# Graph attention, output projection and graph convolution over 1250 nodes

A Trainium2 kernel in raw Bass, and a series of changes to it. Each change is traced through the code, then its result is given.

The kernel runs in stages: node features are projected, edges are counted into `count_T`, twelve attention heads are prepared and evaluated, and their outputs are combined and passed through graph convolution layers. In `attend`, the vector engine writes scores into a ring of four buffers, the scalar engine applies `ACT.Exp`, the vector engine multiplies by the edge counts, and the tensor engine accumulates the weighted features and the sums of the weights in PSUM. Each of the six passes of its loop covers two heads, with `PAIR` = 40 steps per pass and `lift` and `h_in` double-buffered by `q`. The sync engine reloads a buffer once `weight_used` shows that the tensor engine has finished with it. Inside a stage, order between engines comes from explicit semaphore increments and waits.

## The inputs

The reference program's inputs, by name, type and shape:

~~~text
x: float32 [1250, 768]
src: int32 [41250]
dst: int32 [41250]
edge_weight1: float32 [41250, 1]
L0_gnn_W_ah: float32 [768, 768]
L0_gnn_b_ah: float32 [768]
L0_gnn_W0: float32 [768, 768]
L0_gnn_a_src0: float32 [4, 192]
L0_gnn_a_dst0: float32 [4, 192]
L0_gnn_b0: float32 [768]
L0_gnn_W1: float32 [768, 768]
L0_gnn_a_src1: float32 [4, 192]
L0_gnn_a_dst1: float32 [4, 192]
L0_gnn_b1: float32 [768]
L0_gnn_W2: float32 [768, 768]
L0_gnn_a_src2: float32 [4, 192]
L0_gnn_a_dst2: float32 [4, 192]
L0_gnn_b2: float32 [768]
L0_gnn_W_out: float32 [2304, 768]
L0_gnn_b_out: float32 [768]
L1_gnn_W1: float32 [768, 768]
L1_gnn_b1: float32 [768]
L1_gnn_W2: float32 [768, 768]
L1_gnn_b2: float32 [768]
~~~

## The kernel

This version passes the check below. Parts that the changes do not touch are left out, as marked.

~~~python
from contextlib import ExitStack
import concourse.bass as bass
from concourse import mybir
F32 = mybir.dt.float32
F32R = mybir.dt.float32r
BF16 = mybir.dt.bfloat16
F16 = mybir.dt.float16
I32 = mybir.dt.int32
U16 = mybir.dt.uint16
ALU = mybir.AluOpType
ACT = mybir.ActivationFunctionType
AX_X = mybir.AxisListType.X
N = 1250
T = 125
NT = N // T
PAIRS = NT // 2
D = 768
KF = D // 128
LAYERS = 3
HEADS = 4
C = D // HEADS
HALL = LAYERS * HEADS
TERMS = 2 * HALL
PARTS = KF
KO = LAYERS * D // 128
E = 41250
CHUNKS = -(-E // 128)
FULL = E // 128
CROWS = 3
CCOLS = CROWS * 128
PAD_NODE = 2000
CSTEP = 3
HOTS = 4
SW = 417
FAR = 1e30
NO_MAX = -3e38
EXP_CAP = 1e30
SLOPE = 0.2
EXACT = 4096
LN_EPS = 1e-5
HALF = N // 2
GT = NT // 2
RING = 4
# ... lines 44 to 50 left out
class Core:
    def __init__(self, nc, ctx):
        self.nc, self.ctx = nc, ctx
    def sem(self, name):
        return self.ctx.enter_context(self.nc.semaphore(name))
    def dram(self, name, shape, dt=F32):
        return self.nc.dram_tensor(name, shape, dt, kind="Internal").ap()
def split_low(nc, out, whole, high):
    return nc.vector.tensor_tensor(out, whole, high.bitcast(F32), ALU.subtract)
def raw_and_low(nc, mem, name, feature_tiles):
    raw = mem.enter_context(nc.sbuf_tensor(f"{name}_raw", [128, feature_tiles, D], F32))
# ... lines 62 to 64 left out
def nodes_in(nc, k, a):
    with ExitStack() as mem:
        def sb(name, shape, dt=F32):
            return mem.enter_context(nc.sbuf_tensor(name, shape, dt))
# ... lines 69 to 122 left out
        def _(sp):
            load_pair(sp, 0)
            sp.wait_ge(pads_set, 1)
            for which, arr in ((0, a["src"]), (1, a["dst"])):
                rows = arr[0:FULL * 128].rearrange("(r f) -> r f", f=128)
                sp.dma_start(edge_i[:, which, 0:2, :],
                             rows[0:256, :].rearrange("(c p) f -> p c f", p=128)).then_inc(edges_loaded, 16)
                sp.dma_start(edge_i[0:FULL - 256, which, 2, :], rows[256:FULL, :]).then_inc(edges_loaded, 16)
                sp.dma_start(edge_i[FULL - 256:FULL - 255, which, 2, 0:E - FULL * 128],
                             arr[FULL * 128:E].rearrange("(r f) -> r f", r=1)).then_inc(edges_loaded, 16)
            with sp.Fori(1, PAIRS) as i:
                sp.wait_ge(x_turned, i)
                load_pair(sp, i)
            sp.wait_ge(ranges_ready, 1)
            for n in range(3):
                sp.dma_start(k.ranges_row[0:1, n * NT:(n + 1) * NT], ranges_i[:, n:n + 1]).then_inc(ranges_moved, 16)
            sp.wait_ge(ranges_moved, 48)
        @block.gpsimd
        def _(pool):
            nc.gpsimd.memset(edge_i[:, :, :, :], PAD_NODE).then_inc(pads_set, 1)
            nc.gpsimd.memset(k.ident[:, :], 0.0).then_inc(fills, 1)
            pool.wait_ge(fills, 1)
            nc.gpsimd.affine_select(out=k.ident[:, :], in_=k.ident[:, :], compare_op=ALU.not_equal, fill=1.0, base=0,
                                    pattern=[[-1, 128]], channel_multiplier=1).then_inc(consts_ready, 1)
            nc.gpsimd.memset(ones[:, :], 1.0).then_inc(consts_ready, 1)
            nc.gpsimd.iota(k.iota_i[:, :], pattern=[[1, 3 * SW]], base=0, channel_multiplier=0).then_inc(iota_ready, 1)
            nc.gpsimd.iota(tile_lo_i[:, :], pattern=[[0, 1]], base=0, channel_multiplier=T).then_inc(iota_ready, 1)
            nc.gpsimd.memset(k.loop_strip[:, :], 0.0).then_inc(fills, 1)
            pool.wait_ge(fills, 2)
            nc.gpsimd.affine_select(out=k.loop_strip[:, N:N + T], in_=k.loop_strip[:, N:N + T],
                                    compare_op=ALU.not_equal, fill=1.0, base=0, pattern=[[-1, T]],
                                    channel_multiplier=1)
            nc.gpsimd.memset(k.zeros[:, :], 0.0)
            nc.gpsimd.memset(k.far[:, :], FAR)
            nc.gpsimd.memset(k.eps[:, :], LN_EPS)
            nc.gpsimd.memset(k.neg_half[:, :], -0.5)
        @block.vector
        def _(dve):
# ... lines 161 to 175 left out
            for m in range(KF):
                cols = slice(m * 128, (m + 1) * 128)
                dve.wait_ge(wah_hi_ready, m + 1)
                split_low(nc, w_lo[:, :, cols], w_raw[:, :, cols], w_hi[:, :, cols]).then_inc(wah_lo_ready, 1)
            split_x(1)
            dve.wait_ge(edges_loaded, 96)
# ... lines 182 to 222 left out
        def _(pe):
# ... lines 224 to 233 left out
            def multiply(i, first=False):
                pair = bass.ds(2 * T * (i % 2), 2 * T)
                for m in range(KF):
# ... lines 237 to 243 left out
                    for f in range(KF):
                        last = three_passes(nc, summed[:, m, 0:2 * T], (w_hi[:, f, cols], w_lo[:, f, cols]),
                                            (xT_hi[:, f, pair], xT_lo[:, f, pair]), f == 0, f == KF - 1)
                    last.then_inc(x1_summed, 1)
            pe.sem_inc(x1_copied, KF)
            def turn_next_and_multiply(i):
                pe.wait_ge(xT_lo_ready, i + 1)
# ... lines 251 to 272 left out
        def _(act):
            for m in range(KF):
                cols = slice(m * 128, (m + 1) * 128)
                act.dma_start(w_raw[:, :, cols], a["W_ah"].rearrange("(k p) n -> p k n", p=128)[:, :, cols]
                              ).then_inc(weights_loaded[m], 16)
            act.dma_start(bias[:, :], a["b_ah_cols"]).then_inc(bias_loaded, 16)
            def high_x(i):
                hold(act, k.held, x_turned, i + 1)
                nc.scalar.activation(slot(xT_hi, i), turned.rearrange("p b (k n) -> p b k n", k=2), ACT.Copy
                                     ).then_inc(xT_hi_ready, 1)
            high_x(0)
            for m in range(KF):
                cols = slice(m * 128, (m + 1) * 128)
                act.wait_ge(weights_loaded[m], 16)
                nc.scalar.activation(w_hi[:, :, cols], w_raw[:, :, cols], ACT.Copy).then_inc(wah_hi_ready, 1)
            act.wait_ge(bias_loaded, 16)
            def take_x1(i):
                for m in range(KF):
                    if m % 2 == 0:
                        act.wait_ge(x1_summed, i * KF + m + 2)
                    if m == 0:
                        act.wait_ge(x1_lo_ready, i + 1)
                    nc.scalar.activation(x1[:, m, :], summed[:, m, 0:2 * T], ACT.Relu, bias=bias[:, m:m + 1])
                    nc.scalar.activation(k.x1_hi[:, m, bass.ds(2 * T * i, 2 * T)], summed[:, m, 0:2 * T], ACT.Relu,
                                         bias=bias[:, m:m + 1]).then_inc(x1_copied, 1)
            act.sem_inc(x1_lo_ready, 1)
            with act.Fori(0, PAIRS - 1) as i:
                high_x(i + 1)
                take_x1(i)
            take_x1(PAIRS - 1)
def counts(nc, k, a, count_T):
    with ExitStack() as mem:
        def sb(name, shape, dt=F32):
            return mem.enter_context(nc.sbuf_tensor(name, shape, dt))
        src_hot = sb("src_hot", [128, HOTS, CSTEP, 3 * SW], BF16)
        dst_hot = sb("dst_hot", [128, HOTS, CSTEP, T], BF16)
        count_tile = sb("count_tile", [T, 2, 3, SW])
        att = sb("att_spread", [128, 2, D])
        weighted = sb("weighted", [128, 2, 2, D])
        root = sb("root", [T, NT])
# ... lines 313 to 321 left out
        deg_root = k.sem("deg_root")
        layer_loaded = k.sem("layer_loaded")
        weighted_ready = k.sem("weighted_ready")
        weighted_summed = k.sem("weighted_summed")
        most = NT * (CHUNKS // CSTEP + 2)
        GROUPS = ((0, 4, 6), (4, 4, 7), (8, 2, 6))
        block = mem.enter_context(nc.Block())
        def ring_slot(eng, n):
            return eng.snap((n - 1) % HOTS, min_val=0, max_val=HOTS - 1)
        @block.sync
        def _(sp):
            for n, l in enumerate(reversed(range(LAYERS))):
                if n:
                    sp.wait_ge(weighted_ready, KF * n)
                sp.dma_start(k.w_raw[:, :, :], a["W_gat"][l, :, :].rearrange("(k p) n -> p k n", p=128)
                             ).then_inc(layer_loaded, 16)
                sp.dma_start(att[:, :, :], a["att_rows"][l:l + 1, :, :].to_broadcast([128, 2, D])
                             ).then_inc(layer_loaded, 16)
        @block.gpsimd
        def _(pool):
            pool.sem_inc(weighted_summed, 2)
            with pool.Fori(0, LAYERS) as n:
                pool.wait_ge(layer_loaded, 32 * n + 32)
                for f in range(KF):
                    pool.wait_ge(weighted_summed, KF * n + f + 1)
                    nc.gpsimd.tensor_tensor(weighted[:, f % 2, :, :],
                                            k.w_raw[:, f, :].unsqueeze(1).to_broadcast([128, 2, D]), att[:, :, :],
                                            ALU.mult).then_inc(weighted_ready, 1)
        @block.vector
        def _(dve):
            made = nc.vector.alloc_register("made")
            nc.vector.reg_mov(made, 1)
            dve.sem_inc(hots_used, HOTS)
            with dve.Fori(0, NT) as t:
                first = nc.vector.value_load(k.ranges_row[0:1, bass.ds(t, 1)], min_val=0, max_val=CHUNKS)
                end = nc.vector.value_load(k.ranges_row[0:1, bass.ds(t + NT, 1)], min_val=1, max_val=CHUNKS + 1)
                tile_lo = nc.vector.snap(T * t, min_val=0, max_val=N - T)
                with dve.Fori(first, end, CSTEP) as c:
                    n = nc.vector.snap(made, min_val=1, max_val=most)
                    slot = ring_slot(nc.vector, n)
                    dve.wait_ge(hots_used, n)
                    for j in range(CSTEP):
                        nc.vector.tensor_scalar(src_hot[:, bass.ds(slot, 1), j, :].rearrange("p o n -> p (o n)"),
                                                k.iota_h[:, :], k.src_col[:, bass.ds(c + j, 1)], None, ALU.is_equal)
                    nc.vector.tensor_tensor(dst_hot[:, bass.ds(slot, 1), :, :].rearrange("p o c n -> p (o c) n"),
                                            k.iota_h[:, bass.ds(tile_lo, T)].unsqueeze(1).to_broadcast([128, CSTEP, T]),
                                            k.dst_col[:, bass.ds(c, CSTEP)].unsqueeze(2).to_broadcast([128, CSTEP, T]),
                                            ALU.is_equal).then_inc(hots_ready, 1)
                    nc.vector.reg_add(made, made, 1)
            dve.wait_ge(deg_root, 1)
            nc.vector.reciprocal(k.dinv[:, :], root[:, :])
        @block.tensor
        def _(pe):
            pe.sem_inc(counts_copied, 2)
            pe.sem_inc(turned_copied, 3)
            taken = nc.tensor.alloc_register("taken")
            nc.tensor.reg_mov(taken, 1)
# ... lines 379 to 402 left out
            def turn_tile(t, j, groups):
                flat = count_tile[:, j, :, :].rearrange("p a b -> p (a b)")
                pe.wait_ge(counts_copied, t + 3)
                for g in groups:
                    s0, w, bank = GROUPS[g]
                    pe.wait_ge(turned_copied, 3 * t + (g + 1 if g < 2 else 4))
                    for s in range(w):
                        last = nc.tensor.transpose(ps[0:T, bank, s * T:(s + 1) * T],
                                                   flat[:, (s0 + s) * T:(s0 + s + 1) * T], k.ident[0:T, 0:T])
                    last.then_inc(counts_turned, 1)
# ... lines 413 to 425 left out
        def _(act):
            act.sem_inc(no_edge_ready, 1)
            def take_tile(t):
                mine = count_tile[:, bass.ds(t % 2, 1), :, :].rearrange("p o a b -> p (o a) b")
# ... lines 430 to 436 left out
            def take_turned(t):
                for g, (s0, w, bank) in enumerate(GROUPS):
                    hold(act, k.held, counts_turned, 3 * t + g + 1)
                    nc.scalar.activation(count_T[:, s0:s0 + w, bass.ds(T * t, T)],
                                         ps[0:T, bank, 0:w * T].rearrange("p (a b) -> p a b", b=T), ACT.Copy
                                         ).then_inc(turned_copied, 1)
            def sum_weighted(piece, b):
# ... lines 444 to 458 left out
def heads_in(nc, k, a):
    with ExitStack() as mem:
        def sb(name, shape, dt=F32):
            return mem.enter_context(nc.sbuf_tensor(name, shape, dt))
# ... lines 463 to 466 left out
        h_out = [sb(f"h_out{b}", [T, D]) for b in range(2)]
        dst_term = sb("dst_term", [T, HALL, NT])
        rows = sb("term_rows", [TERMS, N])
        src_spread = [sb(f"src_spread{h}", [T, N]) for h in range(HEADS)]
# ... lines 471 to 475 left out
        all_top = sb("all_top", [1, 1])
        w_raw = k.w_raw
        ps = k.ps
        shares = [(0, 416, 4), (416, 416, 5), (832, N - 832, 6)]
        deg_step = k.sem("deg_step")
        wa_split = k.sem("wa_split")
        terms_summed = k.sem("terms_summed")
        rows_turned = k.sem("rows_turned")
        rows_copied = k.sem("rows_copied")
        rows_stored = k.sem("rows_stored")
# ... lines 486 to 495 left out
        LIFT = 5
        DEG_AT = NT * TERMS
# ... lines 498 to 500 left out
        def w_att_of(l):
            at = (LAYERS - 1 - l) * KF
            return k.w_att[:, at:at + KF, :]
        part_k = KF // PARTS
        @block.sync
        def _(sp):
            def load_weights(l):
                sp.dma_start(w_raw[:, :, :], w_all[:, bass.ds(l, 1), :, :].rearrange("p l k n -> p (l k) n")
                             ).then_inc(raw_loaded, 16)
            def load_spread(l, h):
                sp.dma_start(src_spread[h][:, :], k.src_row_d[bass.ds(l * 2 * HEADS + h, 1), :].to_broadcast([T, N])
                             ).then_inc(spread_loaded[h], 16)
            sp.wait_ge(rows_stored, 16)
            for h in range(HEADS):
                load_spread(0, h)
            with sp.Fori(0, LAYERS - 1) as l:
                sp.wait_ge(w_lo_ready, PARTS * (l + 1))
                load_weights(l + 1)
                for h in range(HEADS):
                    sp.wait_ge(maxima_step, l * layer_maxima + (h + 1) * NT + 1)
                    load_spread(l + 1, h)
        @block.scalar
        def _(act):
            for l in range(LAYERS):
                nc.scalar.activation(wa_hi[:, :, l, :], w_att_of(l), ACT.Copy).then_inc(wa_split, 1)
            act.sem_inc(h_copied, 2)
            def high_weights():
                for part in range(PARTS):
                    ks = slice(part_k * part, part_k * (part + 1))
                    nc.scalar.activation(w_hi[:, ks, :], w_raw[:, ks, :], ACT.Copy).then_inc(w_hi_ready, 1)
            def multiply_layer(l):
                for t in range(NT):
                    act.wait_ge(h_summed, l * NT + t + 1)
                    act.wait_ge(h_stored[t % 2], (l * (NT // 2) + t // 2 + 1) * 16)
                    nc.scalar.activation(h_out[t % 2][:, :].rearrange("p (s n) -> p s n", s=2),
                                         ps[0:T, 2 * (t % 2):2 * (t % 2) + 2, 0:D // 2], ACT.Copy).then_inc(h_copied, 1)
                    act.wait_ge(h_copied, l * NT + t + 3)
                    act.dma_start(k.h_d[:, bass.ds(l * HEADS, HEADS), t, :],
                                  h_out[t % 2][:, :].rearrange("p (h c) -> p h c", c=C)).then_inc(h_stored[t % 2], 16)
            high_weights()
            for n, (at, w, bank) in enumerate(shares):
                act.wait_ge(terms_summed, n + 1)
                nc.scalar.activation(rows[:, at:at + w], ps[0:TERMS, bank, 0:w], ACT.Copy).then_inc(rows_copied, 1)
            act.wait_ge(rows_copied, 3)
            act.dma_start(k.src_row_d, rows[:, :]).then_inc(rows_stored, 16)
            act.sem_inc(h_stored[0], 16)
            act.sem_inc(h_stored[1], 16)
            with act.Fori(0, LAYERS - 1) as l:
                multiply_layer(l)
                act.wait_ge(raw_loaded, (l + 1) * 16)
                act.wait_ge(h_copied, (l + 1) * NT + 2)
                high_weights()
            multiply_layer(LAYERS - 1)
            for g, w in ((0, 4), (1, 4), (2, 2)):
                act.wait_ge(rows_turned, g + 2)
                nc.scalar.activation(rows[:, 4 * g * T:(4 * g + w) * T], ps[0:TERMS, 4 + g, 0:w * T],
                                     ACT.Copy).then_inc(rows_copied, 1)
            act.wait_ge(rows_copied, 6)
            act.dma_start(k.lift_d, rows[:, :]).then_inc(rows_stored, 16)
            act.wait_ge(rows_stored, 32)
            for b in range(2):
                act.wait_ge(h_stored[b], (LAYERS * (NT // 2) + 1) * 16)
        @block.vector
        def _(dve):
            nc.vector.tensor_reduce(deg_top[:, :], k.deg[:, :], op=ALU.max, axis=AX_X).then_inc(deg_step, 1)
            dve.wait_ge(wa_split, LAYERS)
            for l in range(LAYERS):
                last = split_low(nc, wa_lo[:, :, l, :], w_att_of(l), wa_hi[:, :, l, :])
            last.then_inc(wa_split, 1)
            def low_weights(l):
                for part in range(PARTS):
                    ks = slice(part_k * part, part_k * (part + 1))
                    dve.wait_ge(w_hi_ready, PARTS * l + part + 1)
                    split_low(nc, w_lo[:, ks, :], w_raw[:, ks, :], w_hi[:, ks, :]).then_inc(w_lo_ready, 1)
            low_weights(0)
            dve.wait_ge(rows_turned, 1)
            by_head = ps[0:T, 7, 0:NT * TERMS].rearrange("p (t l s h) -> p l s h t", t=NT, l=LAYERS, s=2)
            def all_heads(x):
                return x.rearrange("p (l h) t -> p l h t", l=LAYERS)
            nc.vector.tensor_copy(all_heads(k.src_term[:, :, :]), by_head[:, :, 0, :, :])
            nc.vector.tensor_scalar(all_heads(k.src_drop[:, :, :]), by_head[:, :, 0, :, :], SLOPE - 1.0, None, ALU.mult)
            nc.vector.tensor_copy(all_heads(dst_term[:, :, :]), by_head[:, :, 1, :, :]).then_inc(terms_taken, 1)
            nc.vector.tensor_reduce(all_top[:, :], ps[0:1, 7, DEG_AT:DEG_AT + T], op=ALU.max, axis=AX_X
# ... lines 584 to 587 left out
            nc.vector.tensor_copy(k.large_counts[:, :], all_top[:, :])
            dve.sem_inc(maxima_step, 1)
            dve.wait_ge(terms_taken, 1)
            def take_maxima(l):
# ... lines 592 to 607 left out
                link(nc.vector.tensor_tensor(top[:, :, :], top[:, :, :], mine, ALU.add))
                link(nc.vector.tensor_scalar(low[:, :, :], top[:, :, :], SLOPE, None, ALU.mult))
                link(nc.vector.tensor_tensor(top[:, :, :], top[:, :, :], low[:, :, :], ALU.max))
                pairs = lifts[:, :, bass.ds(l * 2 * HEADS, 2 * HEADS)].rearrange("p t (h u) -> p h u t", u=2)
                link(nc.vector.tensor_tensor(pairs[:, :, 0, :], mine, top[:, :, :], ALU.subtract))
                link(nc.vector.scalar_tensor_tensor(out=pairs[:, :, 1, :], in0=mine, scalar=SLOPE,
                                                    in1=top[:, :, :], op0=ALU.mult, op1=ALU.subtract))
            with dve.Fori(0, LAYERS - 1) as l:
                take_maxima(l)
                low_weights(l + 1)
            take_maxima(LAYERS - 1)
        @block.tensor
        def _(pe):
            pe.wait_ge(wa_split, LAYERS + 1)
            for at, w, bank in shares:
                for f in range(KF):
                    nodes = slice(at, at + w)
                    last = three_passes(nc, ps[0:TERMS, bank, 0:w],
                                        (wa_hi[:, f, :, :].rearrange("p l h -> p (l h)"),
                                         wa_lo[:, f, :, :].rearrange("p l h -> p (l h)")),
                                        (k.x1_hi[:, f, nodes], k.x1_lo[:, f, nodes]), f == 0, f == KF - 1)
                last.then_inc(terms_summed, 1)
            pe.wait_ge(rows_copied, len(shares))
            for t in range(NT):
                last = nc.tensor.transpose(ps[0:T, 7, t * TERMS:(t + 1) * TERMS], rows[:, t * T:(t + 1) * T],
                                           k.ident[0:TERMS, 0:TERMS])
            pe.wait_ge(deg_step, 1)
            last = nc.tensor.transpose(ps[0:1, 7, DEG_AT:DEG_AT + T], deg_top[:, :], k.ident[0:T, 0:T])
            last.then_inc(rows_turned, 1)
            with pe.Fori(0, LAYERS) as l:
                for t in range(NT):
                    pe.wait_ge(h_copied, l * NT + t + 1)
                    for f in range(KF):
                        if t == 0 and f % part_k == 0:
                            pe.wait_ge(w_lo_ready, PARTS * l + f // part_k + 1)
                        for s in range(2):
                            nodes = slice(t * T, (t + 1) * T)
                            cols = slice(s * D // 2, (s + 1) * D // 2)
                            last = three_passes(nc, ps[0:T, 2 * (t % 2) + s, 0:D // 2],
                                                (k.x1_hi[:, f, nodes], k.x1_lo[:, f, nodes]),
                                                (w_hi[:, f, cols], w_lo[:, f, cols]), f == 0, f == KF - 1)
                    last.then_inc(h_summed, 1)
            pe.wait_ge(lift_step, LIFT * LAYERS)
            for t in range(NT):
                last = nc.tensor.transpose(ps[0:TERMS, 4 + t // 4, (t % 4) * T:(t % 4 + 1) * T], lifts[:, t, :],
                                           k.ident[0:T, 0:T])
                if t % 4 == 3 or t == NT - 1:
                    last.then_inc(rows_turned, 1)
def attend(nc, k, a, count_T, wo_raw):
    with ExitStack() as mem:
        def sb(name, shape, dt=F32):
            return mem.enter_context(nc.sbuf_tensor(name, shape, dt))
        lift = [sb(f"lift{q}", [T, 2, N]) for q in range(2)]
        h_in = [sb(f"h_in{q}", [T, NT, C + 1]) for q in range(2)]
        score = [sb(f"score{r}", [T, HALF]) for r in range(RING)]
        weight = [sb(f"weight{r}", [T, HALF]) for r in range(RING)]
        sums = [sb(f"sums{g}", [T, GT, C + 1]) for g in range(2)]
        inverse = [sb(f"inverse{g}", [T, GT, 1]) for g in range(2)]
        normed = [sb(f"normed{g}", [T, GT, C]) for g in range(2)]
        bias = sb("gat_bias", [T, HALL + 1, C])
        ps = k.ps
        banks = [ps[0:T, 3 * g:3 * g + 3, :].rearrange("p b (m n) -> p (b m) n", m=2) for g in range(2)]
        wo_loaded = k.sem("wo_loaded")
        bias_loaded = k.sem("gat_bias_loaded")
        lift_loaded = [[k.sem(f"lift_loaded{q}_{g}") for g in range(2)] for q in range(2)]
        h_loaded = [[k.sem(f"h_loaded{q}_{g}") for g in range(2)] for q in range(2)]
        ones_set = k.sem("ones_set")
# ... lines 675 to 682 left out
        PAIR = 4 * NT
        GROUPS = 4
        block = mem.enter_context(nc.Block())
        def group_of(i):
            return i // NT % 2, i % NT, i // (2 * NT)
        @block.sync
        def _(sp):
            def load_head(head, q):
                for g in range(2):
                    cols = slice(g * HALF, (g + 1) * HALF)
                    tiles = slice(g * GT, (g + 1) * GT)
                    sp.dma_start(lift[q][:, :, cols], k.lift_d[bass.ds(2 * head, 2), cols].rearrange(
                        "(o u) n -> o u n", o=1).to_broadcast([T, 2, HALF])).then_inc(lift_loaded[q][g], 16)
                    sp.dma_start(h_in[q][:, tiles, 0:C], k.h_d[:, bass.ds(head, 1), tiles, :].rearrange(
                        "p o t c -> p (o t) c")).then_inc(h_loaded[q][g], 16)
            load_head(0, 0)
            sp.wait_ge(h_loaded[0][1], 16)
            load_head(1, 1)
            sp.dma_start(bias[:, 1:, :], a["b_gat"].rearrange("(o h c) -> o h c", o=1, c=C).to_broadcast([T, HALL, C])
                         ).then_inc(bias_loaded, 16)
            sp.wait_ge(h_loaded[1][1], 16)
            sp.dma_start(wo_raw[:, :, :], a["W_out"].rearrange("(k p) n -> p k n", p=128)).then_inc(wo_loaded, 16)
            sp.sem_inc(cat_stored[0], 16)
            sp.sem_inc(cat_stored[1], 16)
            def store(n, g, slot):
                sp.wait_ge(biased, n + 1)
                sp.dma_start(k.cat_d[:, g * GT:(g + 1) * GT, bass.ds(slot, 1), :].rearrange("p t o c -> p t (o c)"),
                             normed[g][:, :, :]).then_inc(cat_stored[g], 16)
            def store_group(p, gg):
                store(p * GROUPS + gg, (gg + 1) % 2, 2 * p + (gg + 1) // 2)
            with sp.Fori(0, HALL // 2 - 1) as p:
                for gg in range(GROUPS):
                    store_group(p, gg)
                    if gg >= 2:
                        q = gg - 2
                        sp.wait_ge(weight_used, p * PAIR + 2 * NT * (q + 1) + RING)
                        load_head(2 * (p + 1) + q, q)
            sp.sem_inc(lift_loaded[0][0], 16)
            for gg in range(GROUPS):
                store_group(HALL // 2 - 1, gg)
            store(2 * HALL, 1, HALL)
            sp.wait_ge(wo_loaded, 16)
            for g in range(2):
                sp.wait_ge(cat_stored[g], (HALL + 1 + g) * 16)
        @block.vector
        def _(dve):
            dve.sem_inc(weight_ready, RING)
            dve.sem_inc(weight_used, RING - 1)
            dve.sem_inc(norm_step, 6)
            def make_score(p, i):
                g, s, q = group_of(i)
                cols = slice(g * HALF, (g + 1) * HALF)
                if s == 0:
                    dve.wait_ge(lift_loaded[q][g], (p + 1) * 16)
                head = 2 * (p % (HALL // 2)) + q
                dve.wait_ge(weight_ready, p * PAIR + i + 1)
                nc.vector.scalar_tensor_tensor(out=score[i % RING][:, :], in0=lift[q][:, 1, cols],
                                               scalar=k.src_drop[:, bass.ds(head, 1), s], in1=lift[q][:, 0, cols],
                                               op0=ALU.add, op1=ALU.max).then_inc(score_ready, 1)
            def normalise(n, g, before):
                dve.wait_ge(sums_copied, n + 2)
                base = 6 + 3 * n
                nc.vector.tensor_scalar(inverse[g][:, :, :], sums[g][:, :, C:C + 1], 1e-16, None,
                                        ALU.add).then_inc(norm_step, 1)
                dve.wait_ge(norm_step, base + 1)
                nc.vector.reciprocal(inverse[g][:, :, :], inverse[g][:, :, :]).then_inc(norm_step, 1)
                dve.wait_ge(norm_step, base + 2)
                dve.wait_ge(cat_stored[g], before * 16 + 16)
                nc.vector.tensor_tensor(normed[g][:, :, :], sums[g][:, :, 0:C],
                                        inverse[g][:, :, :].to_broadcast([T, GT, C]), ALU.mult).then_inc(norm_step, 1)
            make_score(0, 0)
            with dve.Fori(0, HALL // 2) as p:
                for i in range(PAIR):
                    g, s, q = group_of(i)
                    make_score(p + (i + 1) // PAIR, (i + 1) % PAIR)
                    dve.wait_ge(exp_ready, p * PAIR + i + 1)
                    dve.wait_ge(weight_used, p * PAIR + i + 1)
                    nc.vector.scalar_tensor_tensor(out=weight[i % RING][:, :], in0=score[i % RING][:, :], scalar=EXP_CAP,
                                                   in1=count_T[:, s, g * HALF:(g + 1) * HALF], op0=ALU.min,
                                                   op1=ALU.mult).then_inc(weight_ready, 1)
                    if s == 6:
                        gg = i // NT
                        normalise(p * GROUPS + gg, (gg + 1) % 2, 2 * p + gg // 2)
            normalise(2 * HALL, 1, HALL)
        @block.scalar
        def _(act):
            act.sem_inc(sums_copied, 1)
            def copy_sums(n, g):
                act.wait_ge(weight_used, n * NT + RING)
                act.wait_ge(norm_step, 3 * n + 3)
                nc.scalar.activation(sums[g][:, :, :], banks[g][:, 0:GT, 0:C + 1], ACT.Copy).then_inc(sums_copied, 1)
            with act.Fori(0, HALL // 2) as p:
                for i in range(PAIR):
                    g, s, q = group_of(i)
                    hold(act, k.held, score_ready, p * PAIR + i + 1)
                    nc.scalar.activation(score[i % RING][:, :], score[i % RING][:, :], ACT.Exp,
                                         bias=k.src_term[:, bass.ds(2 * p + q, 1), s]).then_inc(exp_ready, 1)
                    if s == 3:
                        gg = i // NT
                        copy_sums(p * GROUPS + gg, (gg + 1) % 2)
            copy_sums(2 * HALL, 1)
        @block.tensor
        def _(pe):
            for b in range(3):
                for half in range(2):
                    last = nc.tensor.matmul(ps[0:T, 3 + b, half * 256:(half + 1) * 256], k.zeros[0:T, 0:T],
                                            k.zeros[0:T, 0:256], start=True, stop=True)
            last.then_inc(weight_used, 1)
            pe.wait_ge(ones_set, 2)
            with pe.Fori(0, HALL // 2) as p:
                for i in range(PAIR):
                    g, s, q = group_of(i)
                    if s == 0:
                        pe.wait_ge(sums_copied, p * GROUPS + i // NT + 1)
                    pe.wait_ge(weight_ready, p * PAIR + i + 1 + RING)
                    if g == 0 and s % GT == 0:
                        pe.wait_ge(h_loaded[q][s // GT], (p + 1) * 16)
                    for t in range(GT):
                        last = nc.tensor.matmul(banks[g][:, t, 0:C + 1], weight[i % RING][:, t * T:(t + 1) * T],
                                                h_in[q][:, s, :], start=(s == 0 and t % 2 == 0), stop=(s == NT - 1),
                                                skip_group_check=True)
                    last.then_inc(weight_used, 1)
        @block.gpsimd
        def _(pool):
            for q in range(2):
                nc.gpsimd.memset(h_in[q][:, :, C:C + 1], 1.0).then_inc(ones_set, 1)
            nc.gpsimd.memset(bias[:, 0:1, :], 0.0).then_inc(ones_set, 1)
            pool.wait_ge(ones_set, 3)
            pool.wait_ge(bias_loaded, 16)
            def add_bias(n, g, slot):
                hold(pool, k.held, norm_step, 3 * n + 9)
                nc.gpsimd.tensor_tensor(normed[g][:, :, :], normed[g][:, :, :],
                                        bias[:, bass.ds(slot, 1), :].to_broadcast([T, GT, C]), ALU.add
                                        ).then_inc(biased, 1)
            with pool.Fori(0, HALL // 2) as p:
                for gg in range(GROUPS):
                    add_bias(p * GROUPS + gg, (gg + 1) % 2, 2 * p + (gg + 1) // 2)
            add_bias(2 * HALL, 1, HALL)
def combine(nc, k, a, wo_raw, wo_lo, xs_raw):
    with ExitStack() as mem:
        def sb(name, shape, dt=F32):
            return mem.enter_context(nc.sbuf_tensor(name, shape, dt))
        groups = [(f, min(4, KO - f)) for f in range(0, KO, 4)]
        NG = len(groups)
        BANKS = (0, 1, 2, 7, 0)
        AHEAD = 2
        WHILE_LOADED = 6
        LN = 5
        wo_hi = sb("wo_hi", [128, KO, D], F32R)
        cat = [sb(f"cat{g}", [T, w * 128]) for g, (f, w) in enumerate(groups)]
        catT_hi = [sb(f"catT_hi{g}", [128, w, T], F32R) for g, (f, w) in enumerate(groups)]
        catT_lo = [sb(f"catT_lo{g}", [128, w, T], F32R) for g, (f, w) in enumerate(groups)]
        x_in = sb("x_res", [T, D])
        y = sb("y_pre", [T, D])
# ... lines 837 to 860 left out
        def _(sp):
            def load_cat(t, g):
                f, w = groups[g]
                sp.dma_start(cat[g][:, :], k.cat_d[:, bass.ds(t, 1), 1:, :].rearrange("p o h c -> p (o h c)")[
                    :, f * 128:(f + w) * 128]).then_inc(cat_loaded[g], 16)
            def load_x(t):
                sp.dma_start(x_in[:, :], a["x"][bass.ds(t * T, T), :]).then_inc(x_loaded, 16)
            for g in range(NG):
                load_cat(0, g)
            load_x(0)
            sp.dma_start(b_row[:, :], a["b_out"].rearrange("(o n) -> o n", o=1).to_broadcast([T, D])
                         ).then_inc(row_loaded, 16)
            sp.sem_inc(x2_stored, 16)
            with sp.Fori(0, NT) as t:
                after = (t + 1) % NT
                for g in range(NG):
                    sp.wait_ge(cat_turned, t * NG + g + 1)
                    load_cat(after, g)
                sp.wait_ge(ln_step, (t + 2) * LN + 2)
                load_x(after)
                sp.wait_ge(x2_ready, t + 1)
                sp.dma_start(k.x2_d[:, bass.ds(t, 1), :].rearrange("p o n -> p (o n)"), y[:, :]).then_inc(x2_stored, 16)
            sp.wait_ge(x2_stored, NT * 16 + 16)
            for g in range(NG):
                sp.wait_ge(cat_loaded[g], NT * 16 + 16)
            sp.wait_ge(x_loaded, NT * 16 + 16)
        @block.gpsimd
        def _(pool):
            with pool.Fori(0, NT) as t:
                pool.wait_ge(ln_step, (t + 2) * LN + LN)
                nc.gpsimd.tensor_tensor(rstd[:, :], mean_var[:, 1:2], k.eps[0:T, :], ALU.add).then_inc(rstd_step, 1)
                pool.wait_ge(rstd_step, 2 * t + 1)
                nc.gpsimd.tensor_tensor(rstd[:, :], rstd[:, :], k.neg_half[0:T, :], ALU.pow).then_inc(rstd_step, 1)
                hold(pool, k.held, x2_ready, t + 1)
                nc.gpsimd.tensor_tensor(xs_raw[:, bass.ds(t, 1), :].rearrange("p o n -> p (o n)"), y[:, :],
                                        k.dinv[:, bass.ds(t, 1)].to_broadcast([T, D]), ALU.mult).then_inc(x2_scaled, 1)
        @block.scalar
        def _(act):
            def high_group(t, g):
                act.wait_ge(cat_turned, t * NG + g + 1)
                nc.scalar.activation(catT_hi[g][:, :, :], turned(g), ACT.Relu).then_inc(catT_hi_ready, 1)
            def high_weights(first, end):
                for f in range(first, end):
                    nc.scalar.activation(wo_hi[:, f, :], wo_raw[:, f, :], ACT.Copy).then_inc(wo_hi_ready, 1)
            high_weights(0, WHILE_LOADED)
            for g in range(AHEAD):
                high_group(0, g)
            high_weights(WHILE_LOADED, KO)
            with act.Fori(0, NT) as t:
                for g in range(NG):
                    high_group(t + (g + AHEAD) // NG, (g + AHEAD) % NG)
# ... lines 912 to 951 left out
        def _(pe):
            pe.sem_inc(x2_scaled, 1)
            pe.sem_inc(ln_step, 2 * LN)
            def turn_group(t, g):
                f, w = groups[g]
                pe.wait_ge(cat_loaded[g], 16 * t + 16)
                for j in range(w):
                    last = nc.tensor.transpose(ps[:, BANKS[g], j * T:(j + 1) * T], cat[g][:, j * 128:(j + 1) * 128],
                                               k.ident[0:T, 0:T])
                last.then_inc(cat_turned, 1)
            for g in range(AHEAD):
                turn_group(0, g)
            with pe.Fori(0, NT) as t:
                pe.wait_ge(ln_step, t * LN + 1)
                for g, (f0, w) in enumerate(groups):
                    ahead = g + AHEAD
                    if ahead == NG:
                        pe.wait_ge(catT_lo_ready, t * NG + NG)
                    turn_group(t + ahead // NG, ahead % NG)
                    pe.wait_ge(catT_lo_ready, t * NG + g + 1)
                    pe.wait_ge(wo_lo_ready, f0 + w)
                    for f in range(w):
                        for s in range(2):
                            cols = slice(s * 384, (s + 1) * 384)
                            last = three_passes(nc, ps[0:T, bass.ds(3 + s + 2 * (t % 2), 1), 0:384].rearrange(
                                "p o n -> p (o n)"), (catT_hi[g][:, f, :], catT_lo[g][:, f, :]),
                                (wo_hi[:, f0 + f, cols], wo_lo[:, f0 + f, cols]), f0 + f == 0, f0 + f == KO - 1)
                last.then_inc(out_summed, 1)
def convolve(nc, k, a, count_T, xs_raw, out):
    with ExitStack() as mem:
        def sb(name, shape, dt=F32):
            return mem.enter_context(nc.sbuf_tensor(name, shape, dt))
        P = 2 * T
        BANKS = KF // 2
        LN = 3
# ... lines 987 to 1086 left out
        def _(act):
# ... lines 1088 to 1091 left out
            def high_weights(layer):
                for part in range(PARTS):
                    act.wait_ge(w_loaded[part], 16 * layer + 16)
                    ks = slice(part * part_k, (part + 1) * part_k)
                    nc.scalar.activation(w_hi[:, ks, :], w_raw[:, ks, :], ACT.Copy).then_inc(w_hi_ready, 1)
            def high_agg(n):
                for b in range(BANKS):
# ... lines 1099 to 1123 left out
        def _(dve):
# ... lines 1125 to 1127 left out
            def low_weights(layer):
                for part in range(PARTS):
                    dve.wait_ge(w_hi_ready, PARTS * layer + part + 1)
                    ks = slice(part * part_k, (part + 1) * part_k)
                    split_low(nc, w_lo[:, ks, :], w_raw[:, ks, :], w_hi[:, ks, :]).then_inc(w_lo_ready, 1)
            def low_agg(n):
                for b in range(BANKS):
# ... lines 1135 to 1139 left out
            def add_row(n, t, j, row):
                hold(dve, k.held, gcn_summed, n + 1)
                nc.vector.scalar_tensor_tensor(
                    out=halves(y[j][:, :]), in0=ps[0:T, 3 + 2 * j:5 + 2 * j, 0:384], scalar=k.dinv[:, bass.ds(t, 1)],
                    in1=halves(row), op0=ALU.mult, op1=ALU.add).then_inc(y_ready, 1)
            def add_first(c, j):
                dve.wait_ge(xs_next, 2 * c + j + 1)
# ... lines 1147 to 1166 left out
            with dve.Fori(0, PAIRS) as c:
                low_agg(c + PAIRS)
                for j in range(2):
# ... lines 1170 to 1179 left out
                    nc.vector.tensor_scalar(y[j][:, :], y[j][:, :], mean_var[j][:, 0:1], rstd[j][:, :],
                                            ALU.subtract, ALU.mult).then_inc(result_ready, 1)
        @block.tensor
        def _(pe):
# ... lines 1184 to 1235 left out
def program(nc, a, out, stages=6):
    with ExitStack() as ctx:
        k = Core(nc, ctx)
        def sb(name, shape, dt=F32, stack=ctx):
            return stack.enter_context(nc.sbuf_tensor(name, shape, dt))
        k.held = k.sem("held")
        k.ps = ctx.enter_context(nc.psum_tensor("ps", [128, 8, 512], F32))
# ... lines 1243 to 1260 left out
        with ExitStack() as early:
# ... lines 1262 to 1264 left out
            with ExitStack() as edges:
# ... lines 1266 to 1271 left out
                k.no_edge = early.enter_context(nc.sbuf_tensor("no_edge", [T, NT, 3 * SW], BF16, side="right"))
# ... lines 1273 to 1286 left out
def kernel(**inputs):
# ... lines 1288 to 1305 left out
    for name, value in arrays.items():
        arrays[name] = np.ascontiguousarray(value)
        aps[name] = nc.dram_tensor(name, value.shape, mybir.dt.from_np(value.dtype), kind="ExternalInput").ap()
    out = nc.dram_tensor("out", (N, D), F32, kind="ExternalOutput").ap()
# ... lines 1310 to 1312 left out
~~~

## The check

Each version is built for the chip and then run in the instruction-level simulator with its race detector on. The run must end, and the outputs must be finite and agree with the reference within bounds. A version can fail by a data race (a PSUM bank conflict among them), a semaphore race, a deadlock, NaN or inf, wrong values, a read of memory that it has not written, or a refusal by the build. The simulator fills memory that was never written with NaN and refuses most reads of bytes that still belong to an earlier tile.

## Change 1, to the kernel above

~~~diff
--- before.py
+++ after.py
@@ -335,8 +335,7 @@
                     sp.wait_ge(weighted_ready, KF * n)
                 sp.dma_start(k.w_raw[:, :, :], a["W_gat"][l, :, :].rearrange("(k p) n -> p k n", p=128)
                              ).then_inc(layer_loaded, 16)
-                sp.dma_start(att[:, :, :], a["att_rows"][l:l + 1, :, :].to_broadcast([128, 2, D])
-                             ).then_inc(layer_loaded, 16)
+                sp.dma_start(att[:, :, :], a["att_rows"][l:l + 1, :, :].to_broadcast([128, 2, D])).then_inc(layer_loaded, 16)
         @block.gpsimd
         def _(pool):
             pool.sem_inc(weighted_summed, 2)
@@ -345,8 +344,8 @@
                 for f in range(KF):
                     pool.wait_ge(weighted_summed, KF * n + f + 1)
                     nc.gpsimd.tensor_tensor(weighted[:, f % 2, :, :],
-                                            k.w_raw[:, f, :].unsqueeze(1).to_broadcast([128, 2, D]), att[:, :, :],
-                                            ALU.mult).then_inc(weighted_ready, 1)
+                                            k.w_raw[:, f, :].unsqueeze(1).to_broadcast([128, 2, D]), att[:, :, :], ALU.mult
+                                            ).then_inc(weighted_ready, 1)
         @block.vector
         def _(dve):
             made = nc.vector.alloc_register("made")
@@ -538,8 +537,8 @@
                     act.dma_start(k.h_d[:, bass.ds(l * HEADS, HEADS), t, :],
                                   h_out[t % 2][:, :].rearrange("p (h c) -> p h c", c=C)).then_inc(h_stored[t % 2], 16)
             high_weights()
-            for n, (at, w, bank) in enumerate(shares):
-                act.wait_ge(terms_summed, n + 1)
+            act.wait_ge(terms_summed, 1)
+            for at, w, bank in shares:
                 nc.scalar.activation(rows[:, at:at + w], ps[0:TERMS, bank, 0:w], ACT.Copy).then_inc(rows_copied, 1)
             act.wait_ge(rows_copied, 3)
             act.dma_start(k.src_row_d, rows[:, :]).then_inc(rows_stored, 16)
@@ -551,8 +550,8 @@
                 act.wait_ge(h_copied, (l + 1) * NT + 2)
                 high_weights()
             multiply_layer(LAYERS - 1)
+            act.wait_ge(rows_turned, 2)
             for g, w in ((0, 4), (1, 4), (2, 2)):
-                act.wait_ge(rows_turned, g + 2)
                 nc.scalar.activation(rows[:, 4 * g * T:(4 * g + w) * T], ps[0:TERMS, 4 + g, 0:w * T],
                                      ACT.Copy).then_inc(rows_copied, 1)
             act.wait_ge(rows_copied, 6)
@@ -626,7 +625,7 @@
                                         (wa_hi[:, f, :, :].rearrange("p l h -> p (l h)"),
                                          wa_lo[:, f, :, :].rearrange("p l h -> p (l h)")),
                                         (k.x1_hi[:, f, nodes], k.x1_lo[:, f, nodes]), f == 0, f == KF - 1)
-                last.then_inc(terms_summed, 1)
+            last.then_inc(terms_summed, 1)
             pe.wait_ge(rows_copied, len(shares))
             for t in range(NT):
                 last = nc.tensor.transpose(ps[0:T, 7, t * TERMS:(t + 1) * TERMS], rows[:, t * T:(t + 1) * T],
@@ -651,8 +650,7 @@
             for t in range(NT):
                 last = nc.tensor.transpose(ps[0:TERMS, 4 + t // 4, (t % 4) * T:(t % 4 + 1) * T], lifts[:, t, :],
                                            k.ident[0:T, 0:T])
-                if t % 4 == 3 or t == NT - 1:
-                    last.then_inc(rows_turned, 1)
+            last.then_inc(rows_turned, 1)
 def attend(nc, k, a, count_T, wo_raw):
     with ExitStack() as mem:
         def sb(name, shape, dt=F32):
@@ -717,7 +715,6 @@
                         q = gg - 2
                         sp.wait_ge(weight_used, p * PAIR + 2 * NT * (q + 1) + RING)
                         load_head(2 * (p + 1) + q, q)
-            sp.sem_inc(lift_loaded[0][0], 16)
             for gg in range(GROUPS):
                 store_group(HALL // 2 - 1, gg)
             store(2 * HALL, 1, HALL)
@@ -734,10 +731,9 @@
                 cols = slice(g * HALF, (g + 1) * HALF)
                 if s == 0:
                     dve.wait_ge(lift_loaded[q][g], (p + 1) * 16)
-                head = 2 * (p % (HALL // 2)) + q
                 dve.wait_ge(weight_ready, p * PAIR + i + 1)
                 nc.vector.scalar_tensor_tensor(out=score[i % RING][:, :], in0=lift[q][:, 1, cols],
-                                               scalar=k.src_drop[:, bass.ds(head, 1), s], in1=lift[q][:, 0, cols],
+                                               scalar=k.src_drop[:, bass.ds(2 * p + q, 1), s], in1=lift[q][:, 0, cols],
                                                op0=ALU.add, op1=ALU.max).then_inc(score_ready, 1)
             def normalise(n, g, before):
                 dve.wait_ge(sums_copied, n + 2)
@@ -750,11 +746,12 @@
                 dve.wait_ge(cat_stored[g], before * 16 + 16)
                 nc.vector.tensor_tensor(normed[g][:, :, :], sums[g][:, :, 0:C],
                                         inverse[g][:, :, :].to_broadcast([T, GT, C]), ALU.mult).then_inc(norm_step, 1)
-            make_score(0, 0)
             with dve.Fori(0, HALL // 2) as p:
+                make_score(p, 0)
                 for i in range(PAIR):
                     g, s, q = group_of(i)
-                    make_score(p + (i + 1) // PAIR, (i + 1) % PAIR)
+                    if i < PAIR - 1:
+                        make_score(p, i + 1)
                     dve.wait_ge(exp_ready, p * PAIR + i + 1)
                     dve.wait_ge(weight_used, p * PAIR + i + 1)
                     nc.vector.scalar_tensor_tensor(out=weight[i % RING][:, :], in0=score[i % RING][:, :], scalar=EXP_CAP,
~~~

The change merges the waits on `terms_summed` and on the last `rows_turned` transposes into one each, calls `make_score(p, 0)` at the top of each loop pass, drops an increment of `lift_loaded[0][0]`, and rewraps two statements. Two things are to be checked: whether each single increment follows every transfer into `ps` it stands for, and whether every `lift_loaded` wait in `make_score` matches the loads issued.

The loop `for at, w, bank in shares:` fills banks 4, 5 and 6 in turn, and `last` after it is the final product into bank 6. The ten later transposes fill the same banks through `4 + t // 4`, and `last` is then the one for `t` = 9. The Trainium skill's page "TensorE: Matmul & The Clock Gate" states that matmuls complete in program order and that a transpose is a matmul in transpose mode. Each single increment therefore covers all three banks. `rows_turned` is 1 after the bank 7 transposes, so `act.wait_ge(rows_turned, 2)` needs the second increment.

`load_head(0, 0)` brings `lift_loaded[0][0]` to 16, and `HALL // 2 - 1` = 5 reloads bring it to 96. `make_score` runs only for `p` 0 to 5 and asks for `(p + 1) * 16`, 16 to 96. The next reload of `lift[0]` waits for `weight_used` at 40p + 24, twenty finished steps of pass p, after the waits at `i` = 0 and 10. For `lift[1]` the figure is 40p + 44, after those at 20 and 30. Every wait is met by its own load alone.

Verdict: it passes the check.

Result: the version passed the check.

## Change 2, on top of change 1

~~~diff
--- before.py
+++ after.py
@@ -715,6 +715,7 @@
                         q = gg - 2
                         sp.wait_ge(weight_used, p * PAIR + 2 * NT * (q + 1) + RING)
                         load_head(2 * (p + 1) + q, q)
+            sp.sem_inc(lift_loaded[0][0], 16)
             for gg in range(GROUPS):
                 store_group(HALL // 2 - 1, gg)
             store(2 * HALL, 1, HALL)
~~~

The change makes the sync engine add 16 to `lift_loaded[0][0]` after its loop of loads and before the last stores. Two things are to be checked: whether the last wait of `make_score` on `lift_loaded[0][0]` is met only once the final load into `lift[0]` has landed, and whether the preceding `weight_used` wait orders that increment after this last wait.

`load_head(0, 0)` gives `lift_loaded[0][0]` 16, and the loop's five passes add 16 each; the load of head 10 at `p` = 4 takes it from 80 to 96. The last wait is `make_score(5, 0)`, for `(p + 1) * 16` = 96. The new `sp.sem_inc(lift_loaded[0][0], 16)` adds another 16, and the sync engine does not wait for that load to land before this increment. While the load is in flight, 80 plus this 16 is already 96.

The last `weight_used` wait before the increment has `p` = 4 and `q` = 1, so it asks for 160 + 40 + 4 = 204. `weight_used` starts with 3 + 1 = 4, so 200 tensor steps are enough, and step 200 needs nothing from the vector engine beyond its multiply 200, the last of pass 4. `make_score(5, 0)` stands after that multiply, at the top of pass 5, so the sync engine can increment before the vector engine reaches its wait. The wait then passes on the wrong increment, and the score can read head 8's values left in `lift[0]`.

Verdict: it fails with a semaphore race.

Result: the version failed with a semaphore race.

~~~text
SemaphoreRace: SP (I-3350) increments semaphore 163:lift_loaded0_0 from 96 to 112 and is not ordered after DVE (I-7449)'s wait for it >= 96, which can be met by SP (I-3295) (incremented it to 96) and also by this update: on hardware the wait may pass after either.
~~~

## Change 3, to the kernel above

~~~diff
--- before.py
+++ after.py
@@ -750,11 +750,12 @@
                 dve.wait_ge(cat_stored[g], before * 16 + 16)
                 nc.vector.tensor_tensor(normed[g][:, :, :], sums[g][:, :, 0:C],
                                         inverse[g][:, :, :].to_broadcast([T, GT, C]), ALU.mult).then_inc(norm_step, 1)
-            make_score(0, 0)
             with dve.Fori(0, HALL // 2) as p:
+                make_score(p, 0)
                 for i in range(PAIR):
                     g, s, q = group_of(i)
-                    make_score(p + (i + 1) // PAIR, (i + 1) % PAIR)
+                    if i < PAIR - 1:
+                        make_score(p, i + 1)
                     dve.wait_ge(exp_ready, p * PAIR + i + 1)
                     dve.wait_ge(weight_used, p * PAIR + i + 1)
                     nc.vector.scalar_tensor_tensor(out=weight[i % RING][:, :], in0=score[i % RING][:, :], scalar=EXP_CAP,
~~~

The change replaces the score made ahead across loop passes with a `make_score(p, 0)` at the top of each pass, and skips the look-ahead at the last `i`. Two things are to be checked: whether the `weight_ready` wait protects `score[0]` at each pass's start, and whether the last wait on `lift_loaded[0][0]`, given sync's `sem_inc`, is met only after the final load into `lift[0]` lands.

`make_score(p, 0)` writes `score[0]`, whose last reader in the pass before is the multiply at `i` = 36, number 40p - 3 overall. `weight_ready` starts at `RING` = 4, so that multiply brings it to 40p + 1, which is exactly what `dve.wait_ge(weight_ready, p * PAIR + i + 1)` asks for at `i` = 0. All these multiplies stand on one in-order queue, so `score[0]` is free at each pass's start.

Six loads into `lift[0]` bring `lift_loaded[0][0]` to 96, the last from 80, and `sp.sem_inc(lift_loaded[0][0], 16)` adds 16 without waiting for that load. `make_score` now goes no further than `p` = 5, which waits for 96. Before its increment the sync engine waits for `weight_used` of 160 + 40 + 4 = 204, that is, 200 tensor steps above the initial 4. These need multiply 200, the last of pass 4. The diff moves `make_score(5, 0)` from before that multiply to after it, so nothing orders the increment behind its wait. With the load in flight, 80 + 16 meets 96, and stale `lift[0]` can be read.

Verdict: it fails with a semaphore race.

Result: the version failed with a semaphore race.

~~~text
SemaphoreRace: SP (I-3354) increments semaphore 163:lift_loaded0_0 from 96 to 112 and is not ordered after DVE (I-7453)'s wait for it >= 96, which can be met by SP (I-3299) (incremented it to 96) and also by this update: on hardware the wait may pass after either.
~~~
